# A change to a kernel

A Trainium2 kernel in raw Bass. Each change is traced through the code before it is run; then its result is given, and at the end why.

## The inputs

The reference program's inputs, by name, type and shape:

~~~text
x: float32 [8, 256, 256]
ctx_1024: float32 [8, 120, 256]
L0_ffn_w1_w: float32 [1024, 256]
L0_ffn_w1_s: float32 [1024]
L0_ffn_w2_w: float32 [1024, 256]
L0_ffn_w2_s: float32 [1024]
L0_ffn_h1_w: float32 [1024, 1024]
L0_ffn_h1_s: float32 [1024]
L0_ffn_h2_w: float32 [1024, 1024]
L0_ffn_h2_s: float32 [1024]
L0_ffn_w3_w: float32 [256, 1024]
L0_ffn_w3_s: float32 [256]
~~~

## The kernel

This version passes the check below.

~~~python
import concourse.bass as bass
from concourse import mybir
from contextlib import ExitStack
NB = 8
TB = 256
D = 256
S = 120
F = 1024
NT = 4
TT = 512
EPS = 1e-5
SETS = [(0, 3), (3, 6), (6, 8)]
PIECES = [(n, k, 1) for n, nk in (("w1", 2), ("w2", 2), ("h1", 8), ("h2", 8)) for k in range(nk)]
PIECES += [("w3", 0, 4), ("w3", 4, 4)]
NP = len(PIECES)
SLOTS = 8
SPIN = (30, 3, 3, 8, 8, 8)
BY_VECTOR = {1, 3, 7, 9, 11, 15, 16, 17, 18, 19}
FLAGS = [(0, 0, 4, ("w1", "w2")), (6, 4, 12, ("h1",)), (0, 0, NP, ("h2", "w3"))]
def xattn_ffn(nc, x, ctx_tok, ctx_feat, w1, w2, h1, h2, w3, cols, s3, out):
    f32, f32r, u16, i32 = mybir.dt.float32, mybir.dt.float32r, mybir.dt.uint16, mybir.dt.int32
    bf16 = mybir.dt.bfloat16
    ALU, ACT = mybir.AluOpType, mybir.ActivationFunctionType
    AX = mybir.AxisListType
    ctx = ExitStack()
    with ctx:
        def sb(name, shape, dt, where=ctx):
            return where.enter_context(nc.sbuf_tensor(name, shape, dt))
        def sem(name):
            return ctx.enter_context(nc.semaphore(name))
        shapes = {"w1": [128, 2, F], "w2": [128, 2, F], "h1": [128, 8, F], "h2": [128, 8, F], "w3": [128, 8, D]}
        raw = {n: nc.dram_tensor(f"raw_{n}", sh, f32, kind="Internal").ap() for n, sh in shapes.items()}
        short = {n: sb(f"{n}_r", sh, f32r) for n, sh in shapes.items()}
        full = {n: w[:, :, :].bitcast(f32) for n, w in short.items()}
        dram = {"w1": w1, "w2": w2, "h1": h1, "h2": h2, "w3": w3}
        xs = sb("xs", [128, 16, D], f32)
        X = [sb(f"X{i}", [128, 2, TT], f32r) for i in range(2)]
        A = [sb(f"A{i}", [128, 8, TT], f32r) for i in range(2)]
        early = ExitStack()
        with early:
            stage = sb("stage", [128, SLOTS, 1024], f32, early)
        B = [sb(f"B{i}", [128, 8, TT], f32r) for i in range(2)]
        ct = sb("ct", [S, 2, D], f32)
        cf = sb("cf", [128, 2, 2, S], f32)
        xn = sb("xn", [128, 2, 2, D], f32)
        xt = sb("xt", [128, 2, 2, TB], f32)
        gl = sb("gl", [S, 2, TB], f32)
        hh = sb("hh", [S, 2, TB], f32)
        SL = sb("SL", [128, 2, TT], f32)
        junk = sb("junk", [128, 1024], bf16)
        ident = sb("ident", [128, 128], f32)
        ones = sb("ones", [128, 1], f32)
        mhalf = sb("mhalf", [128, 2], f32)
        warm = sb("warm", [128, 2], f32)
        sc = sb("sc", [128, 32], f32)
        s3b = sb("s3b", [128, D], f32)
        st = sb("st", [128, 2, 2, 6], f32)
        mv = sb("mv", [128, 2, 2, 2], f32)
        rs = sb("rs", [128, 2, 2], f32)
        fl = sb("fl", [128, NP], f32)
        ft = sb("ft", [1, 3], f32)
        P = [ctx.enter_context(nc.psum_tensor(f"P{i}", [128, 512], f32)) for i in range(8)]
        s_x = [sem(f"s_in{b}") for b in range(NB)]
        s_c = [sem(f"s_c{t}") for t in range(NT)]
        s_sc, s_s3 = sem("s_sc"), sem("s_s3")
        s_pc = [sem(f"s_pc{i}") for i in range(SLOTS)]
        s_cp = sem("s_cp")
        s_again = {n: sem(f"s_again_{n}") for n in shapes}
        s_gen = [sem(f"s_gen{i}") for i in range(3)]
        s_id, s_one, s_mh, s_ve = sem("s_id"), sem("s_one"), sem("s_mh"), sem("s_ve")
        s_st = [sem("s_st1"), sem("s_st2")]
        s_mv = [sem("s_mv1"), sem("s_mv2")]
        s_rs = [sem("s_rs1"), sem("s_rs2")]
        s_xn = [sem("s_xn1"), sem("s_xn2")]
        s_tr = [sem("s_tr1"), sem("s_tr2")]
        s_xt, s_gl, s_X0 = sem("s_xt"), sem("s_gl"), sem("s_X0")
        s_s, s_o = sem("s_s"), sem("s_o")
        s_h, s_x2, s_X1 = sem("s_h"), sem("s_x2"), sem("s_X1")
        s_fl, s_fv, s_fp, s_ft = sem("s_fl"), sem("s_fv"), sem("s_fp"), sem("s_ft")
        s_mm = [sem(f"s_mm{n}") for n in (1, 2, 3, 4)]
        s_sl, s_hp = sem("s_sl"), sem("s_hp")
        s_a0 = [sem(f"s_a0{n}") for n in (1, 2, 3)]
        s_gp = [None, sem("s_gp2"), sem("s_gp3")]
        s_a1 = [sem(f"s_a1{n}") for n in (1, 2, 3)]
        s_y, s_y2, s_out = sem("s_y"), sem("s_y2"), sem("s_out")
        x_v = x.rearrange("(b j p) d -> b p j d", j=2, p=128)
        out_v = out.rearrange("(b j p) d -> b p j d", j=2, p=128)
        def bank(t, i):
            return (34 * t + i) % 6
        def side(b):
            if b == 1:
                return P[4], P[5], P[4], P[5]
            return (P[7], P[6], P[7], P[7]) if b % 2 else (P[6], P[7], P[6], P[6])
        def landed(eng, i):
            eng.wait_ge(s_pc[i % SLOTS], 16 * (i // SLOTS + 1))
        def tested(eng, i):
            v = sum(c in BY_VECTOR for c in range(i))
            eng.wait_ge(s_fv, v)
            eng.wait_ge(s_fl, i - v)
        def halves(i):
            return stage[:, i % SLOTS, :].bitcast(u16)[:, 0::2]
        block = ctx.enter_context(nc.Block())
        @block.sync
        def _(eng):
            def load_x(b):
                eng.dma_start(xs[:, 2 * b:2 * b + 2, :], x_v[b]).then_inc(s_x[b], 16)
            def load_c(t):
                if t:
                    eng.wait_ge(s_o, 2 * t)
                eng.dma_start(cf[:, :, :, :], ctx_feat[:, :, 2 * t:2 * t + 2, :]).then_inc(s_c[t], 16)
                eng.dma_start(ct[:, :, :], ctx_tok[:, 2 * t:2 * t + 2, :]).then_inc(s_c[t], 16)
            def load_w(a, b):
                for i in range(a, b):
                    if i >= SLOTS:
                        eng.wait_ge(s_cp, i - SLOTS + 1)
                        tested(eng, i - SLOTS + 1)
                    n, k, nk = PIECES[i]
                    eng.dma_start(stage[:, i % SLOTS, :].rearrange("p (k o) -> p k o", k=nk),
                                  dram[n][:, k:k + nk, :]).then_inc(s_pc[i % SLOTS], 16)
            def again(i):
                eng.wait_ge(s_ft, i + 1)
                eng.wait_ge(s_cp, FLAGS[i][2])
                v = eng.value_load(ft[0:1, i:i + 1].bitcast(i32))
                with eng.If(v != 0):
                    for n in FLAGS[i][3]:
                        eng.dma_start(raw[n], dram[n]).then_inc(s_again[n], 16)
                        eng.wait_ge(s_again[n], 16)
                        eng.dma_start(full[n], raw[n]).then_inc(s_gen[i], 16)
                    eng.wait_ge(s_gen[i], 16 * len(FLAGS[i][3]))
            load_x(0)
            load_c(0)
            load_x(1)
            load_w(0, 4)
            eng.dma_start(sc[:, :], cols).then_inc(s_sc, 16)
            load_w(4, 12)
            load_x(2)
            again(0)
            load_w(12, 20)
            again(1)
            load_w(20, 22)
            load_c(1)
            load_x(3)
            eng.dma_start(s3b[:, :], s3.broadcast_to([128, D])).then_inc(s_s3, 16)
            for b in range(4, NB):
                load_x(b)
            again(2)
            for t in range(NT):
                if 2 <= t + 1 < NT:
                    load_c(t + 1)
                for half in range(2):
                    eng.wait_ge(s_y2, 2 * t + half + 1)
                    eng.dma_start(out_v[2 * t + half], xs[:, 4 * t + 2 * half:4 * t + 2 * half + 2, :]).then_inc(s_out, 16)
            eng.wait_ge(s_out, 16 * 2 * NT)
        @block.gpsimd
        def _(eng):
            eng.memset(mhalf[:, :], -0.5).then_inc(s_mh, 1)
            eng.memset(ident[:, :], 0.0).then_inc(s_id, 1)
            eng.wait_ge(s_id, 1)
            eng.affine_select(out=ident[:, :], in_=ident[:, :], compare_op=ALU.not_equal, fill=1.0,
                              base=0, pattern=[[-1, 128]], channel_multiplier=1).then_inc(s_id, 1)
            eng.memset(ones[:, :], 1.0).then_inc(s_one, 1)
            eng.wait_ge(s_mh, 1)
            def rstd(norm, b, n):
                eng.wait_ge(s_mv[norm], b + 1)
                eng.tensor_scalar(rs[:, norm, :], mv[:, norm, :, 1], EPS, None, ALU.add).then_inc(s_ve, 1)
                eng.wait_ge(s_ve, n)
                eng.tensor_tensor(rs[:, norm, :], rs[:, norm, :], mhalf[:, :], ALU.pow).then_inc(s_rs[norm], 1)
            def copy(a, b):
                for i in range(a, b):
                    landed(eng, i)
                    n, k, nk = PIECES[i]
                    eng.tensor_copy(short[n][:, k:k + nk, :],
                                    stage[:, i % SLOTS, :].rearrange("p (k o) -> p k o", k=nk)).then_inc(s_cp, 1)
            rstd(0, 0, 1)
            rstd(0, 1, 2)
            copy(0, 4)
            rstd(1, 0, 3)
            copy(4, 6)
            rstd(1, 1, 4)
            copy(6, 20)
            rstd(0, 2, 5)
            copy(20, 22)
            rstd(0, 3, 6)
            rstd(1, 2, 7)
            rstd(1, 3, 8)
            n = 8
            for b in range(4, NB, 2):
                for norm in range(2):
                    for i in range(2):
                        n += 1
                        rstd(norm, b + i, n)
        @block.scalar
        def _(eng):
            def check(*pieces):
                for i in pieces:
                    landed(eng, i)
                    before = sum(c not in BY_VECTOR for c in range(i))
                    if before:
                        eng.wait_ge(s_fl, before)
                    eng.activation(junk[:, :], halves(i), ACT.Copy, accum_out=fl[:, i:i + 1]).then_inc(s_fl, 1)
            def table(func):
                eng.activation(warm[:, :], mhalf[:, :], func)
            def copy_t(b):
                eng.wait_ge(s_tr[0], b + 1)
                if b >= 2:
                    eng.wait_ge(s_s, b - 1)
                eng.activation(xt[:, b % 2, :, :], side(b)[0][:, :].rearrange("p (c t) -> p c t", c=2),
                               ACT.Copy).then_inc(s_xt, 1)
            def act_s(b):
                eng.wait_ge(s_s, b + 1)
                if b >= 2:
                    eng.wait_ge(s_h, b - 1)
                eng.activation(gl[:, b % 2, :], side(b)[1][0:S, 0:TB], ACT.Gelu_apprx_tanh).then_inc(s_gl, 1)
            def first(b):
                eng.wait_ge(s_tr[1], b + 1)
                if b >= 2 and b % 2 == 0:
                    eng.wait_ge(s_mm[0], 16 * (b // 2))
                eng.activation(X[0][:, :, (b % 2) * TB:(b % 2 + 1) * TB], side(b)[3][:, :].rearrange("p (c t) -> p c t", c=2),
                               ACT.Copy).then_inc(s_X0, 1)
            def layer1(t):
                for m in range(9):
                    g = 8 * t + m
                    if m < 8:
                        eng.wait_ge(s_mm[0], 2 * g + 1)
                        if g >= 2:
                            eng.wait_ge(s_hp, g - 1)
                        eng.activation(SL[:, g % 2, :], P[bank(t, 2 * m)][:, :], ACT.Silu,
                                       scale=sc[:, m:m + 1]).then_inc(s_sl, 1)
                    if m >= 1:
                        g -= 1
                        eng.wait_ge(s_hp, g + 1)
                        eng.activation(A[0][:, m - 1, :], P[bank(t, 2 * m - 1)][:, :], ACT.Copy).then_inc(s_a0[0], 1)
                    if t == 0 and m in (1, 3, 5):
                        check({1: 6, 3: 8, 5: 10}[m])
            def layer(t, q):
                n, (m0, m1) = 1 + q // 3, SETS[q % 3]
                dst = (B, A)[n - 1]
                for m in range(m0, m1):
                    p = P[bank(t, 8 + 8 * n + m)]
                    eng.wait_ge(s_mm[n], 8 * t + m + 1)
                    if t == 0 and q == 0 and m == 0:
                        eng.wait_ge(s_cp, NP)
                        tested(eng, NP)
                    if n == 2 and m == 0:
                        eng.wait_ge(s_mm[1], 8 * t + 8)
                    eng.activation(dst[0][:, m, :], p[:, :], ACT.Gelu, scale=sc[:, 8 + 8 * n + m:9 + 8 * n + m]).then_inc(s_a0[n], 1)
                    eng.activation(p[:, :], p[:, :], ACT.Gelu, scale=sc[:, 8 + 8 * n + m:9 + 8 * n + m]).then_inc(s_gp[n], 1)
            eng.wait_ge(s_mh, 1)
            table(ACT.Gelu_apprx_tanh)
            copy_t(0)
            act_s(0)
            check(0)
            copy_t(1)
            act_s(1)
            check(2)
            table(ACT.Silu)
            first(0)
            first(1)
            check(4, 5)
            eng.wait_ge(s_sc, 16)
            for t in range(NT):
                if t:
                    eng.wait_ge(s_mm[3], 2 * t)
                    eng.wait_ge(s_y2, 2 * t)
                layer1(t)
                for q in range(6):
                    if q:
                        layer(t, q - 1)
                    if t + 1 < NT:
                        b = 2 * t + 2
                        if q == 0:
                            if t == 0:
                                check(12, 13, 14)
                            copy_t(b)
                            act_s(b)
                            if t == 0:
                                check(20, 21)
                        if q == 1:
                            copy_t(b + 1)
                            act_s(b + 1)
                        if q == 2:
                            first(b)
                        if q == 3:
                            first(b + 1)
                layer(t, 5)
        @block.vector
        def _(eng):
            def stats(norm, b):
                if norm == 0:
                    eng.wait_ge(s_x[b], 16)
                for j in range(2):
                    eng.bn_stats(st[:, norm, j, :], xs[:, 2 * b + j, :]).then_inc(s_st[norm], 1)
                eng.wait_ge(s_st[norm], 2 * b + 2)
                if b:
                    eng.wait_ge(s_rs[norm], b)
                for j in range(2):
                    last = eng.bn_aggr(mv[:, norm, j, :], st[:, norm, j, :])
                last.then_inc(s_mv[norm], 1)
            def scale(norm, b):
                if norm == 0 and b >= 2:
                    eng.wait_ge(s_tr[1], b - 1)
                eng.wait_ge(s_mv[norm], b + 1)
                eng.wait_ge(s_rs[norm], b + 1)
                if norm == 1:
                    eng.wait_ge(s_tr[0], b + 1)
                for j in range(2):
                    last = eng.tensor_scalar(xn[:, b % 2, j, :], xs[:, 2 * b + j, :], mv[:, norm, j, 0:1],
                                             rs[:, norm, j:j + 1], ALU.subtract, ALU.mult)
                last.then_inc(s_xn[norm], 1)
            def gate(b):
                eng.wait_ge(s_gl, b + 1)
                if b >= 2:
                    eng.wait_ge(s_o, b - 1)
                eng.tensor_tensor(hh[:, b % 2, :], side(b)[1][0:S, 0:TB], gl[:, b % 2, :], ALU.mult).then_inc(s_h, 1)
            def resid(b):
                eng.wait_ge(s_o, b + 1)
                r = xs[:, 2 * b:2 * b + 2, :]
                eng.tensor_tensor(r, side(b)[2][:, :].rearrange("p (j d) -> p j d", j=2), r, ALU.add).then_inc(s_x2, 1)
                eng.wait_ge(s_x2, b + 1)
                stats(1, b)
            def second(b):
                eng.wait_ge(s_X0, b + 1)
                at = slice((b % 2) * TB, (b % 2 + 1) * TB)
                eng.tensor_tensor(X[1][:, :, at], side(b)[3][:, :].rearrange("p (c t) -> p c t", c=2),
                                  X[0][:, :, at].bitcast(f32), ALU.subtract).then_inc(s_X1, 1)
            def check(*pieces):
                for i in pieces:
                    landed(eng, i)
                    eng.tensor_reduce(fl[:, i:i + 1], halves(i), AX.X, ALU.max).then_inc(s_fv, 1)
            def flag(i):
                eng.wait_ge(s_fp, i + 1)
                p, lo, hi, _ = FLAGS[i]
                eng.tensor_reduce(ft[0:1, i:i + 1], P[p][0:1, lo:hi], AX.X, ALU.max).then_inc(s_ft, 1)
            def layer1(t):
                for m in range(9):
                    g = 8 * t + m
                    if m < 8:
                        p = P[bank(t, 2 * m + 1)]
                        eng.wait_ge(s_mm[0], 2 * g + 2)
                        eng.wait_ge(s_sl, g + 1)
                        eng.scalar_tensor_tensor(out=p[:, :], in0=p[:, :], scalar=sc[:, 8 + m:9 + m], in1=SL[:, g % 2, :],
                                                 op0=ALU.mult, op1=ALU.mult).then_inc(s_hp, 1)
                    if m >= 1:
                        g -= 1
                        eng.wait_ge(s_hp, g + 1)
                        eng.wait_ge(s_a0[0], g + 1)
                        eng.tensor_tensor(A[1][:, m - 1, :], P[bank(t, 2 * m - 1)][:, :], A[0][:, m - 1, :].bitcast(f32),
                                          ALU.subtract).then_inc(s_a1[0], 1)
                    if t == 0 and m in (2, 4, 6):
                        check({2: 7, 4: 9, 6: 11}[m])
                    if t == 0 and m == 8:
                        flag(1)
            def layer(t, q):
                n, (m0, m1) = 1 + q // 3, SETS[q % 3]
                dst = (B, A)[n - 1]
                for m in range(m0, m1):
                    p = P[bank(t, 8 + 8 * n + m)]
                    eng.wait_ge(s_gp[n], 8 * t + m + 1)
                    eng.wait_ge(s_a0[n], 8 * t + m + 1)
                    eng.tensor_tensor(dst[1][:, m, :], p[:, :], dst[0][:, m, :].bitcast(f32),
                                      ALU.subtract).then_inc(s_a1[n], 1)
            def layer4(t):
                for half in range(2):
                    i = 2 * t + half
                    p = P[bank(t, 32 + half)]
                    if i == 0:
                        eng.wait_ge(s_s3, 16)
                    eng.wait_ge(s_mm[3], i + 1)
                    for j in range(2):
                        last = eng.tensor_tensor(SL[:, half, j * D:(j + 1) * D], p[:, j * D:(j + 1) * D], s3b[:, :], ALU.mult)
                    last.then_inc(s_y, 1)
                    eng.wait_ge(s_y, i + 1)
                    r = xs[:, 2 * i:2 * i + 2, :]
                    eng.tensor_tensor(r, SL[:, half, :].rearrange("p (j d) -> p j d", j=2), r, ALU.add).then_inc(s_y2, 1)
            stats(0, 0)
            scale(0, 0)
            stats(0, 1)
            scale(0, 1)
            gate(0)
            check(1)
            resid(0)
            gate(1)
            scale(1, 0)
            resid(1)
            check(3)
            scale(1, 1)
            second(0)
            flag(0)
            second(1)
            eng.wait_ge(s_sc, 16)
            for t in range(NT):
                layer1(t)
                for q in range(6):
                    if q:
                        layer(t, q - 1)
                    if t + 1 < NT:
                        b = 2 * t + 2
                        if q == 0:
                            stats(0, b)
                            scale(0, b)
                            if t == 0:
                                check(15, 16, 17, 18, 19)
                            stats(0, b + 1)
                            scale(0, b + 1)
                            gate(b)
                        if q == 1:
                            resid(b)
                            scale(1, b)
                            gate(b + 1)
                        if q == 2:
                            if t == 0:
                                flag(2)
                            second(b)
                            resid(b + 1)
                            scale(1, b + 1)
                        if q == 3:
                            second(b + 1)
                layer(t, 5)
                layer4(t)
        @block.tensor
        def _(eng):
            def turn(norm, b):
                if b == 0 and norm == 0:
                    eng.wait_ge(s_id, 2)
                eng.wait_ge(s_xn[norm], b + 1)
                dst = side(b)[3 if norm else 0]
                for c in range(2):
                    for j in range(2):
                        last = eng.transpose(dst[:, c * TB + j * 128:c * TB + (j + 1) * 128],
                                             xn[:, b % 2, j, c * 128:(c + 1) * 128], ident[:, :])
                last.then_inc(s_tr[norm], 1)
            def score(b):
                eng.wait_ge(s_c[b // 2], 32)
                eng.wait_ge(s_xt, b + 1)
                for c in range(2):
                    last = eng.matmul(side(b)[1][0:S, 0:TB], cf[:, c, b % 2, :], xt[:, b % 2, c, :],
                                      start=(c == 0), stop=(c == 1))
                last.then_inc(s_s, 1)
            def weigh(b):
                eng.wait_ge(s_h, b + 1)
                for j in range(2):
                    last = eng.matmul(side(b)[2][:, j * D:(j + 1) * D], hh[:, b % 2, j * 128:(j + 1) * 128],
                                      ct[:, b % 2, :], start=True, stop=True)
                last.then_inc(s_o, 1)
            def flag(i):
                p, lo, hi, _ = FLAGS[i]
                tested(eng, hi)
                eng.matmul(P[p][0:1, lo:hi], ones[:, :], fl[:, lo:hi], start=True, stop=True).then_inc(s_fp, 1)
            def attend(t, q, k):
                b = 2 * t + 2
                if (q, k) == (0, 4):
                    eng.wait_ge(s_X1, b)
                    turn(0, b)
                if (q, k) == (0, 6):
                    score(b)
                if (q, k) == (1, 3):
                    weigh(b)
                if (q, k) == (1, 5):
                    turn(0, b + 1)
                if (q, k) == (1, 7):
                    eng.wait_ge(s_x2, b + 1)
                    score(b + 1)
                if (q, k) == (2, 1) and t == 0:
                    free(0, 24)
                    flag(2)
                if (q, k) == (2, 2):
                    eng.wait_ge(s_h, b + 2)
                    turn(1, b)
                if (q, k) == (2, 4):
                    weigh(b + 1)
                if (q, k) == (3, 3):
                    turn(1, b + 1)
            def product(out_, a, r, start, stop):
                for h in range(2):
                    last = eng.matmul(out_, a[h], r[h], start=start and h == 0, stop=stop and h == 1)
                return last
            def free(t, i):
                n = 34 * t + i - 6
                if n < 0:
                    return
                tt, k = divmod(n, 34)
                if k < 16:
                    if k % 2 == 0:
                        eng.wait_ge(s_sl, 8 * tt + k // 2 + 1)
                    else:
                        eng.wait_ge(s_a1[0], 8 * tt + k // 2 + 1)
                elif k < 24:
                    eng.wait_ge(s_a1[1], 8 * tt + k - 16 + 1)
                elif k < 32:
                    eng.wait_ge(s_a1[2], 8 * tt + k - 24 + 1)
                else:
                    eng.wait_ge(s_y, 2 * tt + k - 32 + 1)
            def weight(n, general):
                w = (full if general else short)[n]
                return lambda k, at: [w[:, k, at]] * 2
            def parts(act, general):
                def of(k, at):
                    both = [a[:, k, at] for a in act]
                    return [a.bitcast(f32) for a in both] if general else both
                return of
            def layer1(t, general):
                xp = parts(X, general)
                for m in range(8):
                    if t == 0 and m == 7:
                        flag(1)
                    for v, n in enumerate(("w1", "w2")):
                        free(t, 2 * m + v)
                        for k in range(2):
                            last = product(P[bank(t, 2 * m + v)][:, :], weight(n, general)(k, slice(m * 128, (m + 1) * 128)),
                                           xp(k, slice(0, TT)), k == 0, k == 1)
                        last.then_inc(s_mm[0], 1)
            def layer(t, n, general):
                w, src = weight(("h1", "h2")[n - 1], general), parts((A, B)[n - 1], general)
                for s, (m0, m1) in enumerate(SETS):
                    for k in range(8):
                        if s == 0:
                            eng.wait_ge(s_a1[n - 1], 8 * t + k + 1)
                        for m in range(m0, m1):
                            i = 8 + 8 * n + m
                            if k == 0:
                                free(t, i)
                            last = product(P[bank(t, i)][:, :], w(k, slice(m * 128, (m + 1) * 128)),
                                           src(k, slice(0, TT)), k == 0, k == 7)
                            if k == 7:
                                last.then_inc(s_mm[n], 1)
                        if t + 1 < NT:
                            attend(t, 3 * (n - 1) + s, k)
            def layer4(t, general):
                w, src = weight("w3", general), parts(A, general)
                def some(half, j, k0, k1):
                    for k in range(k0, k1):
                        if half == 0 and j == 0:
                            eng.wait_ge(s_a1[2], 8 * t + k + 1)
                        o = (2 * half + j) * 128
                        last = product(P[bank(t, 32 + half)][:, j * D:(j + 1) * D], src(k, slice(o, o + 128)),
                                       w(k, slice(0, D)), k == 0, k == 7)
                    return last
                free(t, 32)
                some(0, 0, 0, 6)
                free(t, 33)
                some(1, 0, 0, 6)
                some(0, 0, 6, 8)
                some(0, 1, 0, 8).then_inc(s_mm[3], 1)
                some(1, 0, 6, 8)
                some(1, 1, 0, 8).then_inc(s_mm[3], 1)
            def either(i, work):
                eng.wait_ge(s_ft, i + 1)
                v = eng.value_load(ft[0:1, i:i + 1].bitcast(i32))
                with eng.If(v != 0):
                    eng.wait_ge(s_gen[i], 16 * len(FLAGS[i][3]))
                    work(True)
                with eng.Else():
                    work(False)
            def spin(n):
                for _ in range(n):
                    eng.matmul(P[3][:, 0:256], pad[:, 0:128], pad[:, :], start=True, stop=True)
            pad = ident[:, :].bitcast(bf16)
            eng.wait_ge(s_id, 2)
            spin(SPIN[0])
            turn(0, 0)
            spin(SPIN[1])
            score(0)
            turn(0, 1)
            spin(SPIN[2])
            weigh(0)
            score(1)
            spin(SPIN[3])
            turn(1, 0)
            weigh(1)
            spin(SPIN[4])
            turn(1, 1)
            eng.wait_ge(s_one, 1)
            flag(0)
            spin(SPIN[5])
            eng.wait_ge(s_cp, 4)
            eng.wait_ge(s_X1, 2)
            either(0, lambda g: layer1(0, g))
            eng.wait_ge(s_cp, 12)
            either(1, lambda g: layer(0, 1, g))
            eng.wait_ge(s_cp, NP)
            def rest(g):
                layer(0, 2, g)
                layer4(0, g)
                for t in range(1, NT):
                    eng.wait_ge(s_X1, 2 * t + 2)
                    layer1(t, g)
                    layer(t, 1, g)
                    layer(t, 2, g)
                    layer4(t, g)
            either(2, rest)
_INS = ["x", "ctx_tok", "ctx_feat", "w1", "w2", "h1", "h2", "w3", "cols", "s3"]
def kernel(x, ctx_1024, L0_ffn_w1_w, L0_ffn_w1_s, L0_ffn_w2_w, L0_ffn_w2_s, L0_ffn_h1_w, L0_ffn_h1_s,
           L0_ffn_h2_w, L0_ffn_h2_s, L0_ffn_w3_w, L0_ffn_w3_s):
    import numpy as np
    import concourse.bacc as bacc
    from concourse.bass_utils import run_bass_kernel_spmd
    def by_input(w):
        w = np.asarray(w)
        return w.T.reshape(-1, 128, w.shape[0]).transpose(1, 0, 2)
    c = np.asarray(ctx_1024)
    arrays = {
        "x": np.asarray(x).reshape(NB * TB, D),
        "ctx_tok": c.transpose(1, 0, 2),
        "ctx_feat": c.reshape(NB, S, 2, 128).transpose(3, 2, 0, 1),
        "w1": by_input(L0_ffn_w1_w), "w2": by_input(L0_ffn_w2_w),
        "h1": by_input(L0_ffn_h1_w), "h2": by_input(L0_ffn_h2_w),
        "w3": by_input(L0_ffn_w3_w),
        "cols": np.concatenate([np.asarray(s).reshape(8, 128).T for s in
                                (L0_ffn_w1_s, L0_ffn_w2_s, L0_ffn_h1_s, L0_ffn_h2_s)], axis=1),
        "s3": np.asarray(L0_ffn_w3_s).reshape(1, D),
    }
    nc = bacc.Bacc("TRN2", target_bir_lowering=False, num_devices=1)
    given, args = {}, []
    for name in _INS:
        a = np.ascontiguousarray(arrays[name])
        given[f"in_{name}"] = a
        args.append(nc.dram_tensor(f"in_{name}", a.shape, mybir.dt.from_np(a.dtype), kind="ExternalInput").ap())
    args.append(nc.dram_tensor("out", (NB * TB, D), mybir.dt.float32, kind="ExternalOutput").ap())
    xattn_ffn(nc, *args)
    r = run_bass_kernel_spmd(nc, [given], core_ids=[0])
    return r.results[0]["out"].reshape(NB, TB, D)
~~~

## The check

Each version is built for the chip and then run in the instruction-level simulator with its race detector on. The run must end, and the outputs must be finite and agree with the reference within bounds. A version can fail by a data race, a semaphore race, a deadlock, NaN or inf, wrong values, a read of memory that it has not written, or a refusal by the build. The simulator fills memory that was never written with NaN and refuses most reads of bytes that still belong to an earlier tile. The race detector takes semaphore waits and drains, with what follows from them, as order. Queue order serves between TensorE's matmuls and transposes, except in the row-tile case below; on another engine it does not order a compute instruction's write after an earlier compute instruction's read, whatever the distance. It also counts as data races, when nothing orders them, two engines on one PSUM bank and 32-partition quadrant, reads included; two matmuls from different row tiles of one tiling mode into one bank and quadrant; and two Pool instructions in which different Q7 cores both read or both write the same 16 partitions, the cores being counted from each operand's start partition. A wait on an engine's compute instruction covers its earlier compute instructions. Most reads of SBUF or PSUM bytes last written under another tensor's name are refused, padding included.

## Change 1, to the kernel above

~~~diff
--- before.py
+++ after.py
@@ -14,8 +14,10 @@
 PIECES += [("w3", 0, 4), ("w3", 4, 4)]
 NP = len(PIECES)
 SLOTS = 8
+SLOT = [0, 1, 2, 3, 4, 5, 6, 7] * 2 + [2, 6, 3, 7, 2, 6]
+VECTOR_TESTS = {9, 11}
+GPSIMD_COPIES = {6, 8}
 SPIN = (30, 3, 3, 8, 8, 8)
-BY_VECTOR = {1, 3, 7, 9, 11, 15, 16, 17, 18, 19}
 FLAGS = [(0, 0, 4, ("w1", "w2")), (6, 4, 12, ("h1",)), (0, 0, NP, ("h2", "w3"))]
 def xattn_ffn(nc, x, ctx_tok, ctx_feat, w1, w2, h1, h2, w3, cols, s3, out):
     f32, f32r, u16, i32 = mybir.dt.float32, mybir.dt.float32r, mybir.dt.uint16, mybir.dt.int32
@@ -64,7 +66,7 @@
         s_c = [sem(f"s_c{t}") for t in range(NT)]
         s_sc, s_s3 = sem("s_sc"), sem("s_s3")
         s_pc = [sem(f"s_pc{i}") for i in range(SLOTS)]
-        s_cp = sem("s_cp")
+        s_cv, s_cg = sem("s_cv"), sem("s_cg")
         s_again = {n: sem(f"s_again_{n}") for n in shapes}
         s_gen = [sem(f"s_gen{i}") for i in range(3)]
         s_id, s_one, s_mh, s_ve = sem("s_id"), sem("s_one"), sem("s_mh"), sem("s_ve")
@@ -92,13 +94,24 @@
                 return P[4], P[5], P[4], P[5]
             return (P[7], P[6], P[7], P[7]) if b % 2 else (P[6], P[7], P[6], P[6])
         def landed(eng, i):
-            eng.wait_ge(s_pc[i % SLOTS], 16 * (i // SLOTS + 1))
+            eng.wait_ge(s_pc[SLOT[i]], 16 * (SLOT[:i].count(SLOT[i]) + 1))
         def tested(eng, i):
-            v = sum(c in BY_VECTOR for c in range(i))
-            eng.wait_ge(s_fv, v)
+            v = len([c for c in VECTOR_TESTS if c < i])
             eng.wait_ge(s_fl, i - v)
+            if v:
+                eng.wait_ge(s_fv, v)
+        def copied(eng, i):
+            g = len([c for c in GPSIMD_COPIES if c < i])
+            eng.wait_ge(s_cv, i - g)
+            if g:
+                eng.wait_ge(s_cg, g)
+        def staged(i):
+            return stage[:, SLOT[i], :].rearrange("p (k o) -> p k o", k=PIECES[i][2])
+        def place(i):
+            n, k, nk = PIECES[i]
+            return short[n][:, k:k + nk, :]
         def halves(i):
-            return stage[:, i % SLOTS, :].bitcast(u16)[:, 0::2]
+            return stage[:, SLOT[i], :].bitcast(u16)[:, 0::2]
         block = ctx.enter_context(nc.Block())
         @block.sync
         def _(eng):
@@ -112,14 +125,14 @@
             def load_w(a, b):
                 for i in range(a, b):
                     if i >= SLOTS:
-                        eng.wait_ge(s_cp, i - SLOTS + 1)
-                        tested(eng, i - SLOTS + 1)
+                        last = max(c for c in range(i) if SLOT[c] == SLOT[i])
+                        copied(eng, last + 1)
+                        tested(eng, last + 1)
                     n, k, nk = PIECES[i]
-                    eng.dma_start(stage[:, i % SLOTS, :].rearrange("p (k o) -> p k o", k=nk),
-                                  dram[n][:, k:k + nk, :]).then_inc(s_pc[i % SLOTS], 16)
+                    eng.dma_start(staged(i), dram[n][:, k:k + nk, :]).then_inc(s_pc[SLOT[i]], 16)
             def again(i):
                 eng.wait_ge(s_ft, i + 1)
-                eng.wait_ge(s_cp, FLAGS[i][2])
+                copied(eng, FLAGS[i][2])
                 v = eng.value_load(ft[0:1, i:i + 1].bitcast(i32))
                 with eng.If(v != 0):
                     for n in FLAGS[i][3]:
@@ -135,11 +148,11 @@
             load_w(4, 12)
             load_x(2)
             again(0)
-            load_w(12, 20)
-            again(1)
-            load_w(20, 22)
+            load_w(12, 17)
             load_c(1)
             load_x(3)
+            again(1)
+            load_w(17, 22)
             eng.dma_start(s3b[:, :], s3.broadcast_to([128, D])).then_inc(s_s3, 16)
             for b in range(4, NB):
                 load_x(b)
@@ -165,21 +178,14 @@
                 eng.tensor_scalar(rs[:, norm, :], mv[:, norm, :, 1], EPS, None, ALU.add).then_inc(s_ve, 1)
                 eng.wait_ge(s_ve, n)
                 eng.tensor_tensor(rs[:, norm, :], rs[:, norm, :], mhalf[:, :], ALU.pow).then_inc(s_rs[norm], 1)
-            def copy(a, b):
-                for i in range(a, b):
-                    landed(eng, i)
-                    n, k, nk = PIECES[i]
-                    eng.tensor_copy(short[n][:, k:k + nk, :],
-                                    stage[:, i % SLOTS, :].rearrange("p (k o) -> p k o", k=nk)).then_inc(s_cp, 1)
             rstd(0, 0, 1)
             rstd(0, 1, 2)
-            copy(0, 4)
             rstd(1, 0, 3)
-            copy(4, 6)
             rstd(1, 1, 4)
-            copy(6, 20)
+            for i in sorted(GPSIMD_COPIES):
+                landed(eng, i)
+                eng.tensor_copy(place(i), staged(i)).then_inc(s_cg, 1)
             rstd(0, 2, 5)
-            copy(20, 22)
             rstd(0, 3, 6)
             rstd(1, 2, 7)
             rstd(1, 3, 8)
@@ -194,7 +200,7 @@
             def check(*pieces):
                 for i in pieces:
                     landed(eng, i)
-                    before = sum(c not in BY_VECTOR for c in range(i))
+                    before = len([c for c in range(i) if c not in VECTOR_TESTS])
                     if before:
                         eng.wait_ge(s_fl, before)
                     eng.activation(junk[:, :], halves(i), ACT.Copy, accum_out=fl[:, i:i + 1]).then_inc(s_fl, 1)
@@ -230,17 +236,18 @@
                         g -= 1
                         eng.wait_ge(s_hp, g + 1)
                         eng.activation(A[0][:, m - 1, :], P[bank(t, 2 * m - 1)][:, :], ACT.Copy).then_inc(s_a0[0], 1)
-                    if t == 0 and m in (1, 3, 5):
-                        check({1: 6, 3: 8, 5: 10}[m])
+                    if t == 0 and m in (2, 3, 5, 6):
+                        check({2: 6, 3: 7, 5: 8, 6: 10}[m])
             def layer(t, q):
                 n, (m0, m1) = 1 + q // 3, SETS[q % 3]
                 dst = (B, A)[n - 1]
                 for m in range(m0, m1):
                     p = P[bank(t, 8 + 8 * n + m)]
                     eng.wait_ge(s_mm[n], 8 * t + m + 1)
-                    if t == 0 and q == 0 and m == 0:
-                        eng.wait_ge(s_cp, NP)
-                        tested(eng, NP)
+                    if t == 0 and q < 2 and m == m0:
+                        i = (14, NP)[q]
+                        copied(eng, i)
+                        tested(eng, i)
                     if n == 2 and m == 0:
                         eng.wait_ge(s_mm[1], 8 * t + 8)
                     eng.activation(dst[0][:, m, :], p[:, :], ACT.Gelu, scale=sc[:, 8 + 8 * n + m:9 + 8 * n + m]).then_inc(s_a0[n], 1)
@@ -251,10 +258,12 @@
             act_s(0)
             check(0)
             copy_t(1)
+            check(1)
             act_s(1)
             check(2)
             table(ACT.Silu)
             first(0)
+            check(3)
             first(1)
             check(4, 5)
             eng.wait_ge(s_sc, 16)
@@ -270,11 +279,11 @@
                         b = 2 * t + 2
                         if q == 0:
                             if t == 0:
-                                check(12, 13, 14)
+                                check(12, 13, 14, 15)
                             copy_t(b)
                             act_s(b)
                             if t == 0:
-                                check(20, 21)
+                                check(16, 17, 18, 19, 20, 21)
                         if q == 1:
                             copy_t(b + 1)
                             act_s(b + 1)
@@ -327,6 +336,10 @@
                 for i in pieces:
                     landed(eng, i)
                     eng.tensor_reduce(fl[:, i:i + 1], halves(i), AX.X, ALU.max).then_inc(s_fv, 1)
+            def copy(*pieces):
+                for i in pieces:
+                    landed(eng, i)
+                    eng.tensor_copy(place(i), staged(i)).then_inc(s_cv, 1)
             def flag(i):
                 eng.wait_ge(s_fp, i + 1)
                 p, lo, hi, _ = FLAGS[i]
@@ -346,8 +359,17 @@
                         eng.wait_ge(s_a0[0], g + 1)
                         eng.tensor_tensor(A[1][:, m - 1, :], P[bank(t, 2 * m - 1)][:, :], A[0][:, m - 1, :].bitcast(f32),
                                           ALU.subtract).then_inc(s_a1[0], 1)
-                    if t == 0 and m in (2, 4, 6):
-                        check({2: 7, 4: 9, 6: 11}[m])
+                    if t == 0 and m == 2:
+                        copy(7)
+                    if t == 0 and m == 3:
+                        copy(9)
+                    if t == 0 and m == 4:
+                        check(9)
+                    if t == 0 and m == 5:
+                        copy(10)
+                    if t == 0 and m == 6:
+                        copy(11)
+                        check(11)
                     if t == 0 and m == 8:
                         flag(1)
             def layer(t, q):
@@ -376,17 +398,20 @@
             scale(0, 0)
             stats(0, 1)
             scale(0, 1)
+            copy(0)
             gate(0)
-            check(1)
+            copy(1, 2)
             resid(0)
+            copy(3)
             gate(1)
             scale(1, 0)
             resid(1)
-            check(3)
+            copy(4)
             scale(1, 1)
             second(0)
+            second(1)
+            copy(5)
             flag(0)
-            second(1)
             eng.wait_ge(s_sc, 16)
             for t in range(NT):
                 layer1(t)
@@ -399,10 +424,12 @@
                             stats(0, b)
                             scale(0, b)
                             if t == 0:
-                                check(15, 16, 17, 18, 19)
+                                copy(12, 13, 14, 15)
                             stats(0, b + 1)
                             scale(0, b + 1)
                             gate(b)
+                            if t == 0:
+                                copy(16, 17, 18, 19, 20, 21)
                         if q == 1:
                             resid(b)
                             scale(1, b)
@@ -572,12 +599,12 @@
             eng.wait_ge(s_one, 1)
             flag(0)
             spin(SPIN[5])
-            eng.wait_ge(s_cp, 4)
+            copied(eng, 4)
             eng.wait_ge(s_X1, 2)
             either(0, lambda g: layer1(0, g))
-            eng.wait_ge(s_cp, 12)
+            copied(eng, 12)
             either(1, lambda g: layer(0, 1, g))
-            eng.wait_ge(s_cp, NP)
+            copied(eng, NP)
             def rest(g):
                 layer(0, 2, g)
                 layer4(0, g)
~~~

### Trace

**1. Hunks.**
- Constants: `SLOT`, `VECTOR_TESTS`, `GPSIMD_COPIES` replace `BY_VECTOR` and `i % SLOTS`.
- `s_cp` is split into `s_cv` and `s_cg`.
- `landed`, `tested` and `halves` are rewritten; `copied`, `staged` and `place` are new.
- `load_w` and `again` use them. On sync, `load_c(1)` and `load_x(3)` move before `again(1)`, and pieces 17..19 after it.
- GpSimd keeps copies 6 and 8 only.
- Scalar tests all but 9 and 11, and its gate on writing `B` becomes `(14, NP)[q]`.
- Vector gains 20 copies and tests only 9 and 11; `flag(0)` moves after `second(1)`.
- Tensor waits `copied(4)`, `copied(12)` and `copied(NP)`.

**2. Slot counts.** NP = 2+2+8+8+2 = 22, and `SLOT` has 16+6 = 22 entries. Slot 2 holds pieces 2, 10, 16, 20; slot 6 holds 6, 14, 17, 21; slot 3 holds 3, 11, 18; slot 7 holds 7, 15, 19. Slots 0, 1, 4, 5 end with 8, 9, 12, 13. `landed(17)` waits `s_pc[6]` ≥ 16*(2+1) = 48, and `landed(21)` waits 64. Both match the DMAs issued into that slot.

**3. Do the prefix counts stand for the right pieces?** A count means "all below i" only if each engine works in ascending order. Vector copies 0; 1,2; 3; 4; 5; 7; 9; 10; 11; 12..15; 16..21, which is ascending and makes 20. GpSimd does 6, 8. Scalar tests 0, 1, 2, 3, 4, 5, 6, 7, 8, 10, 12..15, 16..21: ascending, 20. Vector tests 9, 11. So `copied(14)` is `s_cv` ≥ 12 and `s_cg` ≥ 2; the twelfth vector copy is 13. `tested(11)` is `s_fl` ≥ 10 and `s_fv` ≥ 1. The counts agree.

**4. Can a load overwrite a piece still being read, or a `s_pc` wait be met by a later DMA?** `last = max(c for c in range(i) if SLOT[c] == SLOT[i])`. For i=8, last=0; i=14, last=6, so `copied(7)` includes GpSimd's copy through `s_cg` ≥ 1. For i=16, last=10; i=17, last=14; i=18, last=11, where `tested(12)` takes in Vector's test through `s_fv` ≥ 2; i=20, last=16; i=21, last=17. Every load of pieces 8..21 waits for both readers, and each reader waited on `landed`. One slot therefore never has two DMAs in flight, which is what the Trainium skill's page on DMA asks of a shared semaphore.

**5. The overlap of `B` with `stage`.** `stage` is 8 × 4 KiB per partition, and each `B` is 8 × 2 KiB = 16 KiB. With `B` reusing that space, B[0] chunks 0..2 touch slots 0, 1 and B[1] chunks 0..2 touch slots 4, 5. Is the wait for 14 pieces enough at q=0? The last occupants are 8, 9, 12, 13, all below 14, and `copied(14)` plus `tested(14)` cover copying and testing. Pieces 14..21 lie only in slots 2, 3, 6, 7. Chunks 3..5 reach slots 1, 2, 5, 6, and 6, 7 reach slots 3, 7; both follow the q=1 wait for NP. Later stage reads meet no bytes of `B` in between.

**6. Vector now reads stage itself and later writes B[1].** Its queue does not order a write after an earlier read here. Is there a chain? Copies 12 and 13 increment `s_cv`; Scalar waits `s_cv` ≥ 12, then its activation increments `s_a0[1]`; Vector waits `eng.wait_ge(s_a0[n], 8 * t + m + 1)` before writing. That is a semaphore path. For slots 6, 7 the same path runs through `copied(NP)`. Scalar's own test reads before its B[0] writes are ordered by its wait on `s_fl` in `tested`.

**7. Deadlock, prologue.** Loads 0..7 have no wait on pieces, so copies 0..5 only need them. Scalar's `check(1)` and `check(3)` wait for loads 1 and 3. `check(3)` sits after `first(0)`, which needs `turn(1, 0)`, and Tensor issues that before `flag(0)`. `flag(0)` on Tensor needs `s_fl` ≥ 4, reached after `check(3)`. Vector's `flag(0)` follows `second(1)`, which needs `first(1)`; that needs `turn(1, 1)`, also before Tensor's `flag(0)`. GpSimd reaches copies after `rstd(1, 1, 4)`, fed by `resid(1)`, and Vector's `scale(1, 1)` needs only that rstd. No cycle.

**8. Deadlock, layer1 of t=0.** Tensor's `flag(1)` before m=7 needs `s_fl` ≥ 10 and `s_fv` ≥ 2. Scalar's tenth test is `check(10)` at m=6, needing `s_mm[0]` 13 and `s_hp` 6; Vector's `check(11)` at m=6 needs `s_mm[0]` 14. Tensor has issued the products of m=0..6 by then. Loads 8..11 need `copied(4)` and `tested(4)` at most. Load 15 needs `copied(8)`, reached at Vector m=2, and `check(7)` at Scalar m=3. Load 16 needs copy 10 (m=5) and tests 9 and 10. All progress.

**9. Deadlock, layer h1 of t=0.** Sync: `load_c(1)` waits `s_o` ≥ 2, met in the prologue, and `again(1)` needs `s_ft` 2 and `copied(12)`, met at Vector m=8. Does load 17 wait on something behind it? It needs copies and tests up to 14. Vector's `copy(12, 13, 14, 15)` precedes `gate(2)`; Scalar's `check(12, 13, 14, 15)` precedes `copy_t(2)`. All of these are loaded before `again(1)`. `gate(2)` needs `act_s(2)`, which needs `score(2)`, which needs `s_c[1]` and `turn(0, 2)`, fed by `scale(0, 2)` ahead of the copies. Then load 20 needs copy and test 16, and load 21 needs 17, both earlier in each engine's list. Scalar enters `layer(0, 0)` after testing 21; Vector copies 21 before its own `layer(0, 0)`. Tensor's `free(0, 22)` then gets `s_a1[1]`. This closes without a loop.

**10. Orders that went with the removed GpSimd copies.** `rs` is rewritten by `rstd` after `s_mv[norm]` ≥ b+1. Vector issues that `bn_aggr` after the previous `scale` on the norm and after waiting `s_rs[norm]`, so neither hazard relied on `copy`. The `s_ve` numbers 1..8 keep their order. `cf` and `ct` are still guarded by `s_o` ≥ 2.

**11. PSUM and flags.** `flag(0)` on P[0] is read by Vector before `s_ft`, and Tensor waits `s_ft` in `either(0)` before layer1. `flag(1)` uses P[6] after `s_X1` ≥ 2, and `turn(0, 2)` follows `either(1)`. `flag(2)` on P[0] follows `free(0, 24)`, and bank 24 comes after `either(2)`. No two engines share a bank unordered.

**12. Legality and values.** Vector's `tensor_copy` is SBUF to SBUF, f32 into f32r, with 1024 elements on each side (w3 as 4×256). Vector already produces f32r in `tensor_tensor`. Moving tests to Scalar replaces a max by a sum of nonnegative 16-bit values, which is nonzero in the same cases. `junk` rewrites wait on `s_fl`. The semaphore count rises by one.

**13. Weighing.** No fault was found. The riskiest new access is the early write of B[0] and B[1] into slots 0, 1, 4, 5 while pieces 14..21 may still be staged. It is closed by `i = (14, NP)[q]` with `copied` and `tested`, together with the `SLOT` tail using only 2, 3, 6, 7. The forecast is a pass.

Verdict before the run: it passes the check (chance of passing: 90 in 100).

### Result

The version passed the check.

## Why change 1 passed

A near version deadlocked:

~~~text
DeadlockException: Deadlock detected!
simulate(): machine quiescent with 17 timeline(s) still parked — deadlock:
  core 0 I-110: parked on SemWait { wait: SyncWait { sync_type: semaphore, id: 154, ant_name: Some("s_fl"), wait_mode: sem_ge_imm, wait_value: Some(10), wait_reg: None }, receive_overhead_ns: 0 }
  core 0 I-1744: parked on SemWait { wait: SyncWait { sync_type: semaphore, id: 154, ant_name: Some("s_fl"), wait_mode: sem_ge_imm, wait_value: Some(10), wait_reg: None }, receive_overhead_ns: 12 }
[cut]
~~~

From that version to this one:

~~~diff
--- before.py
+++ after.py
@@ -237,6 +237,6 @@
                         eng.wait_ge(s_hp, g + 1)
                         eng.activation(A[0][:, m - 1, :], P[bank(t, 2 * m - 1)][:, :], ACT.Copy).then_inc(s_a0[0], 1)
-                    if t == 0 and m in (2, 3, 5, 7):
-                        check({2: 6, 3: 7, 5: 8, 7: 10}[m])
+                    if t == 0 and m in (2, 3, 5, 6):
+                        check({2: 6, 3: 7, 5: 8, 6: 10}[m])
             def layer(t, q):
                 n, (m0, m1) = 1 + q // 3, SETS[q % 3]
~~~

The placement that could most easily break is Scalar's test of piece 10. Before its m == 7 products, Tensor runs `flag(1)`, where `tested(eng, hi)` with hi = 12 waits for `s_fl` ≥ 10 (12 less Vector's 9 and 11). Scalar's tenth test is piece 10.

In this version `check({2: 6, 3: 7, 5: 8, 6: 10}[m])` issues it at m == 6. Scalar waits there for `s_mm[0]` ≥ 13 and at most `s_hp` ≥ 6. Tensor's m = 0..6 products give `s_mm[0]` up to 14 without `flag(1)`.

The near version put it at m == 7, behind `eng.wait_ge(s_mm[0], 2 * g + 1)` with g = 7, so 15. Tensor makes the fifteenth increment only after `flag(1)`: Tensor waits for Scalar and Scalar for Tensor.

The message shows two waits parked on `s_fl` ≥ 10 without naming engines. Likely they are Tensor's `flag(1)` and sync's load of piece 16, whose `tested(11)` also asks for 10. The cut lines would hold Scalar's wait.

The deciding rule is in the code: an engine executes its waits in order, so an increment placed behind a wait cannot help meet it.

The trace in hindsight. The forecast was right. Step 8 decided it: it set the tenth test at m=6 against `s_mm[0]` 13 and Tensor's products of m=0..6.

Step 7 is false in "needs only that rstd": `scale(1, 1)` also waits for `s_mv[norm]` ≥ 2 and `s_tr[0]` ≥ 2. Both come earlier, so no cycle follows.

Step 11 is false in "`turn(0, 2)` follows `either(1)`": it runs inside `layer(0, 1, g)`, the work of `either(1)`; that call's `s_ft` ≥ 2 wait orders it after Vector's read of P[6]. The same step's "bank 24 comes after `either(2)`" is false in the same way: bank 24 is written inside `layer(0, 2, g)`, the work of `either(2)`, after that call's `s_ft` ≥ 3 wait.

Step 13 named the `B` overlap as riskiest; the near version broke at the placement step 8 had closed. The pass settles both for the simulator; a chip was not run.

To carry over. When tests or copies move between engines' in-order streams, check for each counted wait that the increment it needs is issued before its own engine waits on anything the waiting engine produces only afterwards.
